# A change to a kernel

A Trainium2 kernel in raw Bass. Each change is traced through the code before it is run; then its result is given, and at the end why.

## The inputs

From the reference program:

~~~python
kernel_name = 'mk_gnn_preln_d1_gnn_r64_e48b2e'
_drawn_inputs = setup_inputs
def setup_inputs(seed: int=0):
    np.random.seed(seed)
    _w = jnp.asarray
    def _rec_inputs():
        import jax
        import jax.numpy as jnp
        _gk = jax.random.key(seed)
        x = -0.0005121 + 1.001 * jax.random.normal(jax.random.fold_in(_gk, 1), (100000, 64), jnp.float32)
        src = jax.random.randint(jax.random.fold_in(_gk, 2), (25000,), 0, 100000, jnp.int32)
        dst = jax.random.randint(jax.random.fold_in(_gk, 3), (25000,), 0, 100000, jnp.int32)
        _o = jnp.argsort(dst, stable=True)
        src = src[_o]
        dst = dst[_o]
        edge_attr_64 = -6.74381e-05 + 0.999835 * jax.random.normal(jax.random.fold_in(_gk, 11), (25000, 64), jnp.float32)
        return (x, src, dst, edge_attr_64)
    x, src, dst, edge_attr_64 = _rec_inputs()
    def _L0_gnn_setup():
        import jax, jax.numpy as jnp
        import numpy as np
        N_NODES = 50000
        N_EDGES = 1250000
        D_NODE = 64
        D_EDGE = 64
        M_OUT = 64
        U_OUT = 64
        key = jax.random.key(seed)
        k1, k2, k3, k4, k5, k6 = jax.random.split(key, 6)
        H = jax.random.normal(k1, (N_NODES, D_NODE), dtype=jnp.float32)
        Xe = jax.random.normal(k2, (N_EDGES, D_EDGE), dtype=jnp.float32)
        id_Xe = jax.random.randint(k3, (2, N_EDGES), 0, N_NODES, dtype=jnp.int64)
        M_W = jax.random.normal(k4, (M_OUT, D_NODE + D_EDGE), dtype=jnp.float32) * 0.05
        M_b = jnp.zeros((M_OUT,), dtype=jnp.float32)
        U_W = jax.random.normal(k5, (U_OUT, D_NODE + M_OUT), dtype=jnp.float32) * 0.05
        U_b = jnp.zeros((U_OUT,), dtype=jnp.float32)
        return {'H': H, 'Xe': Xe, 'id_Xe': id_Xe, 'M_W': M_W, 'M_b': M_b, 'U_W': U_W, 'U_b': U_b}
    _L0_gnn_all = _L0_gnn_setup()
    _L0_gnn_in = {k: v for k, v in _L0_gnn_all.items() if k in ('M_W', 'M_b', 'U_W', 'U_b')}
    del _L0_gnn_all
    return {'x': x, 'src': src, 'dst': dst, 'edge_attr_64': edge_attr_64, 'L0_gnn_M_W': _L0_gnn_in['M_W'], 'L0_gnn_M_b': _L0_gnn_in['M_b'], 'L0_gnn_U_W': _L0_gnn_in['U_W'], 'L0_gnn_U_b': _L0_gnn_in['U_b']}
def setup_inputs(seed=0):
    import zlib
    import numpy as np
    out = dict(_drawn_inputs(seed))
    spreads = {'L0_gnn_M_b': (0.0, 0.741), 'L0_gnn_U_b': (0.0, 0.1)}
    factors = {}
    for name, (base, spread) in spreads.items():
        noise = np.random.default_rng([zlib.crc32(name.encode()), seed]).standard_normal(out[name].shape)
        drawn = base * np.exp(spread * noise) if base else spread * noise
        out[name] = jnp.asarray(drawn.astype(out[name].dtype))
    for name, factor in factors.items():
        out[name] = (out[name] * factor).astype(out[name].dtype)
    return out
~~~

## The kernel

This version passes the check below. Parts that the changes do not touch are left out, as marked.

~~~python
import concourse.bass as bass
from concourse import mybir
from concourse.alu_op_type import AluOpType as ALU
from contextlib import ExitStack
F32 = mybir.dt.float32
I32 = mybir.dt.int32
ACT = mybir.ActivationFunctionType
AX = mybir.AxisListType
P = 128
D = 64
EPS = 1e-5
def gnn_kernel(nc, x, src, dst, edge_attr, M_W, M_b, U_W, U_b, out):
    N = x.shape[0]
    E = src.shape[0]
    G = 8
    GROUP = 2 * P
    CHUNK = G * GROUP
    CHUNKS = N // CHUNK
    HEAD = N - CHUNKS * CHUNK
    HEAD_G = HEAD // GROUP
    HEAD_P = (HEAD - HEAD_G * GROUP) // 2
    R = 2 * G
    HALF = R // 2 * D
    NX = 4
    PAIRS = CHUNKS // 2
    assert CHUNKS % NX == 0 and HEAD % 2 == 0
    J = 8
    BLOCK = P * J
    BLOCKS = -(-E // BLOCK)
    REST_P = (E - (BLOCKS - 1) * BLOCK) // J
    LAG = 3
    assert REST_P * J == E - (BLOCKS - 1) * BLOCK and BLOCKS % 2 == 1 and LAG % 2 == 1
    assert PAIRS - 1 + 2 == BLOCKS and (BLOCKS - LAG - 2) % 2 == 0
    HALF_AT, NODE_AT, YW = 2 * D, 2 * D + 1, 2 * D + 4
    WINDOW = 112
    TILES = -(-E // P)
    FAR = 1 << 20
    FINE = 200
    COARSE = E // FINE
    Q = (CHUNKS + 1) * G // 4
    assert COARSE * FINE == E and COARSE <= P and Q <= P
    ctx = ExitStack()
    with ctx:
        def sb(name, shape, dt=F32):
            return ctx.enter_context(nc.sbuf_tensor(name, shape, dt))
        given = []
        def sem(name, n=0):
            s = ctx.enter_context(nc.semaphore(name))
            if n:
                given.append((s, n))
            return s
        def over(s, n):
            return n + sum(g for t, g in given if t is s)
        messages = nc.dram_tensor("messages", [BLOCKS * BLOCK, YW], F32, kind="Internal").ap()
        table = nc.dram_tensor("table", [(CHUNKS + 1) * CHUNK, D], F32, kind="Internal").ap()
        first_dram = nc.dram_tensor("first_dram", [4 * Q], I32, kind="Internal").ap()
# ... lines 57 to 65 left out
        MH, ME, UH, UZ = range(4)
# ... lines 67 to 101 left out
        res = [sb(f"res{k}", [P, R, D]) for k in range(2)]
        src_all = sb("src_all", [P, BLOCKS, J], I32)
        dst_all = sb("dst_all", [P, BLOCKS, J], I32)
        half_i = sb("half_i", [P, BLOCKS, J], I32)
        odd_i = sb("odd_i", [P, BLOCKS, J], I32)
        number_all = sb("number_all", [P, BLOCKS, J, 2])
        side_all = sb("side_all", [P, BLOCKS, J, 2])
        src_i = [sb(f"src_i{k}", [P, J], I32) for k in range(2)]
        side = [sb(f"side{k}", [P, J, 2]) for k in range(2)]
# ... lines 111 to 133 left out
        bank = [ctx.enter_context(nc.psum_tensor(f"bank{k}", [P, 512], F32)) for k in range(8)]
# ... lines 135 to 222 left out
        def node_rows(t, begin):
            return t[bass.ds(begin, CHUNK), :].rearrange("(g p i) d -> p g (i d)", g=G, i=2)
        def by_group(tile):
            return tile[:].rearrange("p (g i) d -> p g (i d)", i=2)
        def spread(stat, n):
            return stat[:].unsqueeze(2).to_broadcast([P, n, D])
        def pair_of(tile, q):
            return tile[:, 2 * q:2 * q + 2, :].rearrange("p i d -> p (i d)")
        def edges(i, m):
            return 2 * i + m, m % 2, i + m // 2
        def chunk(i, m):
            return NX * i + m, m
        def turns(i, m):
            return i + m // NX
        def before(i, m):
            return 2 * i + m // 2
        def chunk_begin(i, m):
            return 0 if isinstance(i, int) and NX * i + m == CHUNKS else HEAD + (NX * i + m) * CHUNK
        def wait_alone(engine, s, value):
            engine.wait_ge(s, value)
            engine.sem_inc(went, 1)
        def both_ways(engine, fast, slow):
            engine.wait_ge(general_ready, 1)
            unfits = engine.value_load(general[0:1, 0:1], min_val=0, max_val=1)
            with engine.If(unfits == 0):
                fast()
            with engine.Else():
                slow()
        def blocks_alone(engine, step):
            with engine.Fori(0, (BLOCKS - LAG) // 2) as i:
                for k in range(2):
                    step(*edges(i, LAG + k))
        def pairs(engine, pair, windows):
            def block_of(i, m):
                there = windows and not (isinstance(i, int) and LAG + 2 * i + m // 2 >= BLOCKS)
                return edges(i, LAG + m // 2) if there else None
            pair(0, 0, block_of(0, 0), edges(0, LAG - 1) if windows else None, windows)
            loops = (BLOCKS - LAG - 1) // 2
            with engine.Fori(0, loops) as i:
                for m in (2, 4):
                    pair(i, m, block_of(i, m), block_of(i, m - 2), windows)
            for j in range(2 * loops + 1, PAIRS):
                pair(0, 2 * j, block_of(0, 2 * j), block_of(0, 2 * j - 2), windows)
            pair(0, CHUNKS, None, None, windows)
        block = ctx.enter_context(nc.Block())
        @block.sync
        def _(sp):
            for s, n in given:
                sp.sem_inc(s, n)
            def by_edge(dram, b, n, m=P):
                return dram[b * BLOCK:b * BLOCK + n * m * J].rearrange("(b p j) -> p b j", p=m, j=J)
            def load_edges(b, k, t, n=P):
                if t is not None:
                    wait_alone(sp, e_turned, b - 1)
                sp.dma_start(ea[k][:n, :, :], edge_attr[bass.ds(b * BLOCK, n * J), :].rearrange("(p j) d -> p j d", j=J)).then_inc(ea_loaded[k], 16)
            def load_numbers(dram, tile, k):
                b, n = ((0, LAG), (LAG, BLOCKS - 1 - LAG))[k]
                sp.dma_start(tile[:, b:b + n, :], by_edge(dram, b, n)).then_inc(index_loaded[k], 16)
                if k == 1:
                    sp.dma_start(tile[:REST_P, BLOCKS - 1:BLOCKS, :], by_edge(dram, BLOCKS - 1, 1, REST_P)).then_inc(index_loaded[1], 16)
            def load_x(n):
                sp.dma_start(by_group(xs[n]), node_rows(x, HEAD + n * CHUNK)).then_inc(x_loaded[n], 16)
# ... lines 285 to 316 left out
            def load_windows(i, m):
                n, _ = chunk(i, m)
                _, starts = nc.values_load_multi_w_load_instructions(first_row[0:1, bass.ds(n * G, G)], engines=[sp.engine], min_val=0, max_val=E,
                                                                           skip_runtime_bounds_check_because="they count edges: 0 to E")
                if isinstance(i, int) and n == CHUNKS:
                    slots = (BLOCKS // 2 + 1, BLOCKS // 2)
                else:
                    slots = i + (m // 2 + 1) // 2 + 1, i + (m // 2 + 2) // 2
# ... lines 325 to 329 left out
            def fast():
                def edges_and_windows(i, m, next_block, last):
                    if next_block:
                        b, k, t = next_block
                        load_edges(b, k, t, REST_P if last else P)
                    load_windows(i, m)
                    load_windows(i, m + 1)
                sp.wait_ge(bias_rows, 16 * 2 * NX)
                loops = (BLOCKS - 1 - LAG - 2) // 2 - 1
                load_windows(0, 0)
                load_edges(*edges(0, LAG + 1))
                load_windows(0, 1)
                with sp.Fori(0, loops) as i:
                    for m in (2, 4):
                        edges_and_windows(i, m, edges(i, LAG + 1 + m // 2), False)
                for j in range(2 * loops + 1, PAIRS):
                    b = LAG + 1 + j
                    edges_and_windows(0, 2 * j, edges(0, b) if b < BLOCKS else None, b == BLOCKS - 1)
                load_windows(0, CHUNKS)
            def slow():
                load_edges(*edges(0, LAG + 1))
                with sp.Fori(0, (BLOCKS - LAG - 3) // 2) as i:
                    for k in range(2):
                        load_edges(*edges(i, LAG + 2 + k))
                for b in range(LAG + 2 + 2 * ((BLOCKS - LAG - 3) // 2), BLOCKS):
                    load_edges(*edges(0, b), REST_P if b == BLOCKS - 1 else P)
                sp.wait_ge(bias_ready, 1)
                for c in range(CHUNKS + 1):
                    sp.dma_start(table[c * CHUNK:(c + 1) * CHUNK, :].rearrange("(p r) d -> p (r d)", p=P), node_bias[:]).then_inc(table_filled, 16)
                sp.wait_ge(ys_stored[0], over(ys_stored[0], 16 * (BLOCKS // 2 + 1)))
                sp.wait_ge(ys_stored[1], over(ys_stored[1], 16 * (BLOCKS // 2)))
                sp.wait_ge(table_filled, 16 * (CHUNKS + 1))
                sp.dma_start(yt[:], messages[0:P, :]).then_inc(y_loaded, 16)
                with sp.Fori(1, TILES) as t:
                    wait_alone(sp, t_written, 16 * t)
                    sp.dma_start(yt[:], messages[bass.ds(t * P, P), :]).then_inc(y_loaded, 16)
                sp.wait_ge(t_written, 16 * TILES)
                sp.wait_ge(bias_rows, 16 * 2 * NX)
                def load_table(i, m):
                    n, _ = chunk(i, m)
                    wait_alone(sp, pre_ready, over(pre_ready, 2 * (n - 3)))
                    sp.dma_start(win[m % NX][:, :, 0:2 * D], node_rows(table, chunk_begin(i, m))).then_inc(win_loaded[m % NX], 16)
                with sp.Fori(0, CHUNKS // NX) as i:
                    for m in range(NX):
                        load_table(i, m)
                load_table(0, CHUNKS)
            both_ways(sp, fast, slow)
        @block.gpsimd
        def _(pool):
            nc.gpsimd.memset(src_all[:], 0).then_inc(index_cleared, 1)
            nc.gpsimd.memset(dst_all[:], FAR).then_inc(index_cleared, 1)
            nc.gpsimd.memset(weight_in[:], 0.0).then_inc(weight_cleared, 1)
            nc.gpsimd.iota(column[:], pattern=[[1, P]], base=0, channel_multiplier=0, allow_small_or_imprecise_dtypes=True).then_inc(const_ready, 1)
            nc.gpsimd.iota(row[:], pattern=[[0, 1]], base=0, channel_multiplier=1, allow_small_or_imprecise_dtypes=True).then_inc(const_ready, 1)
            nc.gpsimd.iota(begin_i[:], pattern=[[GROUP, 5]], base=HEAD, channel_multiplier=4 * GROUP).then_inc(plan_const, 1)
            nc.gpsimd.iota(allowed_i[:], pattern=[[0, 2]], base=0, channel_multiplier=1).then_inc(plan_const, 1)
            def gather_begin(b, k, t, used=True):
                if used:
                    wait_alone(pool, gathered[k], 16 * J * t)
                nc.gpsimd.tensor_copy(src_i[k][:], src_all[:, b, :] if isinstance(b, int) else src_all[:, bass.ds(b, 1), :].rearrange("p b j -> p (b j)")).then_inc(src_ready, 1)
                if used:
                    wait_alone(pool, g_centred, b - 1)
                wait_alone(pool, src_ready, b + 1)
            def gather_rows(b, k, t, columns=range(J)):
                for j in columns:
                    pool.indirect_dma_start(out=xg[k][:, j, :], out_offset=None, in_=x[:, :],
                                            in_offset=bass.IndirectOffsetOnAxis(ap=src_i[k][:, j:j + 1], axis=0)).then_inc(gathered[k], 16)
            def gather(b, k, t, used=True):
                gather_begin(b, k, t, used)
                gather_rows(b, k, t)
            pool.wait_ge(index_loaded[0], 32)
            gather(*edges(0, 0), False)
            nc.gpsimd.iota(slot[:], pattern=[[P, G], [1, P]], base=0, channel_multiplier=0, allow_small_or_imprecise_dtypes=True).then_inc(const_ready, 1)
            gather(*edges(0, 1), False)
            pool.wait_ge(coarse_ready, 1)
            for s in range(5):
                pool.indirect_dma_start(out=fine[:Q, s, :], out_offset=None, in_=dst.rearrange("(r c) -> r c", c=FINE),
                                        in_offset=bass.IndirectOffsetOnAxis(ap=coarse_i[:Q, s:s + 1], axis=0)).then_inc(fine_loaded, 16)
            gather(*edges(0, 2))
            pool.wait_ge(index_loaded[1], 64)
            gather(*edges(0, LAG))
            def scale(i, m):
                n, _ = chunk(i, m)
                pool.wait_ge(n_rdev, n + 1)
                nc.gpsimd.tensor_tensor(xc[m % 2][:], xc[m % 2][:], spread(rdev[m % 2], R), ALU.mult).then_inc(n_h, 1)
            def add_rows(i, m):
                pool.wait_ge(odd_relu, over(odd_relu, before(i, m) + 1))
                nc.gpsimd.tensor_tensor(res[1][:, G:R, :], res[1][:, G:R, :], xs[m % NX][:, G:R, :], ALU.add).then_inc(odd_added, 1)
            def pair(i, m, b, prev, windows):
                begins, ends = isinstance(i, int) and m == 0, isinstance(i, int) and m == CHUNKS
                gathers = b and not (isinstance(i, int) and b[0] == BLOCKS - 1)
                if gathers:
                    later = edges(i, LAG + 1 + m // 2)
                    gather_begin(*later)
                    gather_rows(*later, range(J - 2))
                if not begins:
                    scale(i, m)
                if gathers:
                    gather_rows(*later, range(J - 2, J))
                if not begins:
                    add_rows(i, m - 1)
                if not begins and not ends:
                    scale(i, m + 1)
            def slow():
                alone = BLOCKS - LAG - 1
                with pool.Fori(0, alone // 2) as i:
                    for k in range(2):
                        gather(*edges(i, LAG + 1 + k))
                gather(*edges(0, BLOCKS - 1))
                nc.gpsimd.memset(t_old[:], 0.0).then_inc(t_cleared, 1)
                pool.wait_ge(t_cleared, 1)
                with pool.Fori(0, TILES) as t:
                    wait_alone(pool, y_read, t + 1)
                    pool.indirect_dma_start(out=t_old[:], out_offset=None, in_=table[:, :],
                                            in_offset=bass.IndirectOffsetOnAxis(ap=read_i[:], axis=0),
                                            bounds_check=N - 1, oob_is_err=False).then_inc(t_read, 16)
                    wait_alone(pool, t_summed, t + 1)
                    wait_alone(pool, y_write, t + 1)
                    pool.indirect_dma_start(out=table[:, :], out_offset=bass.IndirectOffsetOnAxis(ap=write_i[:], axis=0),
                                            in_=t_new[:], in_offset=None,
                                            bounds_check=N - 1, oob_is_err=False).then_inc(t_written, 16)
                pairs(pool, pair, False)
            both_ways(pool, lambda: pairs(pool, pair, True), slow)
        @block.vector
        def _(dve):
            dve.wait_ge(const_ready, 2)
            nc.vector.tensor_scalar(ident[:], column[:], row[:], None, ALU.is_equal).then_inc(ident_ready, 1)
            nc.vector.memset(eps_t[:], EPS).then_inc(ident_ready, 1)
            nc.vector.memset(ones[:], 1.0).then_inc(ident_ready, 1)
            nc.vector.tensor_scalar(below[:], column[:], row[:], None, ALU.is_lt).then_inc(ident_ready, 1)
            for k in range(2):
                nc.vector.memset(hit[k][:], 1.0).then_inc(ident_ready, 1)
                nc.vector.memset(ys[k][:], 0.0).then_inc(ident_ready, 1)
            nc.vector.memset(base[:], float(HEAD // 2)).then_inc(n_base, 1)
            nc.vector.memset(unfit[:], 0.0).then_inc(ident_ready, 1)
            dve.wait_ge(ident_ready, 9)
            steps = []
            def step(instruction):
                steps.append(instruction.then_inc(plan_step, 1))
                dve.wait_ge(plan_step, len(steps))
            def number_blocks(b, n):
                part = slice(b, b + n)
                step(nc.vector.tensor_single_scalar(half_i[:, part, :], dst_all[:, part, :], 1, ALU.logical_shift_right))
                step(nc.vector.tensor_single_scalar(odd_i[:, part, :], dst_all[:, part, :], 1, ALU.bitwise_and))
                step(nc.vector.tensor_copy(number_all[:, part, :, 0:1], half_i[:, part, :].unsqueeze(3)))
                step(nc.vector.tensor_copy(number_all[:, part, :, 1:2], dst_all[:, part, :].unsqueeze(3)))
                step(nc.vector.tensor_scalar(side_all[:, part, :, 0:1], odd_i[:, part, :].unsqueeze(3), -1.0, 1.0, ALU.mult, ALU.add))
                nc.vector.tensor_copy(side_all[:, part, :, 1:2], odd_i[:, part, :].unsqueeze(3)).then_inc(numbers_ready, 1)
            def edge_sum(b, k, t):
                dve.wait_ge(gathered[k], 16 * J * (t + 1))
                nc.vector.tensor_reduce(total_g[:], xg[k][:], AX.X, ALU.add).then_inc(g_total, 1)
            def edge_centre(b, k, t):
                dve.wait_ge(g_total, b + 1)
                dve.wait_ge(h_turned, over(h_turned, b))
                nc.vector.scalar_tensor_tensor(out=hg[:], in0=spread(total_g, J), scalar=-1.0 / D, in1=xg[k][:],
                                               op0=ALU.mult, op1=ALU.add).then_inc(g_centred, 1)
            def edge_variance(b, k, t):
                dve.wait_ge(g_squared, b + 1)
                nc.vector.tensor_reduce(var_g[:], sqg[:], AX.X, ALU.add).then_inc(g_var, 1)
            def edge_inverse(b, k, t):
                dve.wait_ge(g_dev, b + 1)
                nc.vector.reciprocal(rdev_g[:], dev_g[:]).then_inc(g_rdev, 1)
            def edge_scale(b, k, t):
                dve.wait_ge(g_rdev, b + 1)
                nc.vector.tensor_tensor(hg[:], hg[:], spread(rdev_g, J), ALU.mult).then_inc(g_h, 1)
            def edge_norm(b, k, t):
                for part in (edge_sum, edge_centre, edge_variance, edge_inverse, edge_scale):
                    part(b, k, t)
# ... lines 498 to 530 left out
            def sum_rows(i, m):
                n, _ = chunk(i, m)
                dve.wait_ge(x_loaded[m % NX], 16 * (turns(i, m) + 1))
                nc.vector.tensor_reduce(total[:], xs[m % NX][:], AX.X, ALU.add).then_inc(n_total, 1)
            def centre(i, m):
                n, _ = chunk(i, m)
                dve.wait_ge(n_total, n + 1)
                dve.wait_ge(n_turned, over(n_turned, 2 * n - 2))
                nc.vector.scalar_tensor_tensor(out=xc[m % 2][:], in0=spread(total, R), scalar=-1.0 / D, in1=xs[m % NX][:],
                                               op0=ALU.mult, op1=ALU.add).then_inc(n_centred, 1)
            def find_hits(i, m):
                n, _ = chunk(i, m)
                odd = isinstance(i, int) and n == CHUNKS
                dve.wait_ge(win_loaded[m % NX], 16 * G * (turns(i, m) + 1))
                dve.wait_ge(pre_ready, over(pre_ready, 2 * n - 2))
                dve.wait_ge(n_base, n + 1)
                nc.vector.scalar_tensor_tensor(out=hit[m % 2][:WINDOW], in0=slot[:WINDOW], scalar=0.0 if odd else base[:WINDOW, 0:1],
                                               in1=win[m % NX][:WINDOW, :, HALF_AT:HALF_AT + 1].to_broadcast([WINDOW, G, P]),
                                               op0=ALU.add, op1=ALU.is_equal).then_inc(hit_ready, 1)
            def move_base(i, m):
                n, _ = chunk(i, m)
                dve.wait_ge(hit_ready, n + 1)
                nc.vector.tensor_scalar(base[:], base[:], float(CHUNK // 2), None, ALU.add).then_inc(n_base, 1)
            def variance(i, m):
                n, _ = chunk(i, m)
                dve.wait_ge(n_squared, n + 1)
                nc.vector.tensor_reduce(var[:], sq[:], AX.X, ALU.add).then_inc(n_var, 1)
            def inverse(i, m):
                n, _ = chunk(i, m)
                dve.wait_ge(n_dev, n + 1)
                dve.wait_ge(n_h, over(n_h, n - 1))
                nc.vector.reciprocal(rdev[m % 2][:], dev[:]).then_inc(n_rdev, 1)
            def finish(i, m):
                n, k = chunk(i, m)[0], m % 2
                dve.wait_ge(stored[k], over(stored[k], 16 * before(i, m)))
                for h in range(2 - k):
                    dve.wait_ge(pre_ready, over(pre_ready, 2 * n + h + 1))
                    half = slice(h * G, (h + 1) * G)
                    nc.vector.scalar_tensor_tensor(out=res[k][:, half, :], in0=pre[k][h][:].rearrange("p (r d) -> p r d", d=D),
                                                   scalar=0.0, in1=xs[m % NX][:, half, :], op0=ALU.max, op1=ALU.add).then_inc(odd_ready if k else even_ready, 1)
            def invert_scale(n):
                inverse(0, n)
                dve.wait_ge(n_rdev, n + 1)
                nc.vector.tensor_tensor(xc[n][:], xc[n][:], spread(rdev[n], R), ALU.mult).then_inc(n_h, 1)
            plan()
            dve.wait_ge(index_loaded[0], 32)
            number_blocks(0, LAG)
            dve.wait_ge(weight_turned, 1)
            nc.vector.tensor_copy(weight[:].rearrange("p w c -> p (w c)"), pa[:, :]).then_inc(weight_ready, 1)
            edge_norm(*edges(0, 0))
            sum_rows(0, 0)
            centre(0, 0)
            variance(0, 0)
            invert_scale(0)
            edge_norm(*edges(0, 1))
            plan_end()
            sum_rows(0, 1)
            centre(0, 1)
            dve.wait_ge(unfit_counted, 1)
            nc.vector.tensor_scalar(general[:], pre[1][1][0:1, 0:1], 1.0, None, ALU.min).then_inc(general_ready, 1)
            edge_sum(*edges(0, 2))
            edge_centre(*edges(0, 2))
            variance(0, 1)
            edge_variance(*edges(0, 2))
            dve.wait_ge(index_loaded[1], 64)
            number_blocks(LAG, BLOCKS - LAG)
            edge_inverse(*edges(0, 2))
            edge_scale(*edges(0, 2))
            invert_scale(1)
            dve.wait_ge(const_ready, 3)
            def pair(i, m, b, prev, windows):
                begins, ends = isinstance(i, int) and m == 0, isinstance(i, int) and m == CHUNKS
                if not begins:
                    sum_rows(i, m)
                if b:
                    edge_sum(*b)
                if not begins:
                    centre(i, m)
                if b:
                    edge_centre(*b)
                if windows and not begins:
                    find_hits(i, m - 1)
                if not begins:
                    variance(i, m)
                if b:
                    edge_variance(*b)
                if windows and not begins:
                    move_base(i, m - 1)
                if not begins:
                    finish(i, m - 2)
                    inverse(i, m)
                if not begins and not ends:
                    sum_rows(i, m + 1)
                if b:
                    edge_inverse(*b)
                if not begins and not ends:
                    centre(i, m + 1)
                if b:
                    edge_scale(*b)
                if not begins:
                    finish(i, m - 1)
                if not begins and not ends:
                    variance(i, m + 1)
                if windows:
                    find_hits(i, m)
                if not begins and not ends:
                    inverse(i, m + 1)
                if windows and not ends:
                    move_base(i, m)
                if ends:
                    finish(i, m)
            def slow():
                dve.wait_ge(node_bias_loaded, 16)
                nc.vector.tensor_copy(node_bias[:].rearrange("p (r d) -> p r d", d=D),
                                      node_bias_row[:].unsqueeze(1).to_broadcast([P, R, D])).then_inc(bias_ready, 1)
                blocks_alone(dve, edge_norm)
                with dve.Fori(0, TILES) as t:
                    dve.wait_ge(y_loaded, 16 * t + 16)
                    nc.vector.tensor_copy(dcol[:], yt[:, NODE_AT:NODE_AT + 1].to_broadcast([P, P])).then_inc(y_cols, 1)
                    nc.vector.tensor_copy(read_i[:], yt[:, NODE_AT:NODE_AT + 1]).then_inc(y_read, 1)
                    dve.wait_ge(y_rows, t + 1)
                    nc.vector.tensor_scalar(same[:], pa[:, 0:P], yt[:, NODE_AT:NODE_AT + 1], None, ALU.is_equal).then_inc(y_same, 1)
                    dve.wait_ge(y_same, t + 1)
                    nc.vector.tensor_tensor(earlier[:], same[:], below[:], ALU.mult).then_inc(y_earlier, 1)
                    dve.wait_ge(y_earlier, t + 1)
                    nc.vector.tensor_reduce(n_before[:], earlier[:], AX.X, ALU.add).then_inc(y_before, 1)
                    dve.wait_ge(y_before, t + 1)
                    nc.vector.tensor_scalar(at_f[:], n_before[:], 0.0, float(FAR), ALU.is_gt, ALU.mult).then_inc(y_at, 1)
                    dve.wait_ge(y_at, t + 1)
                    nc.vector.tensor_tensor(write_i[:], at_f[:], yt[:, NODE_AT:NODE_AT + 1], ALU.add).then_inc(y_write, 1)
                    dve.wait_ge(y_sum, t + 1)
                    dve.wait_ge(t_read, 16 * t + 16)
                    nc.vector.tensor_tensor(t_half[:], pb[:, 0:D], t_old[:], ALU.add).then_inc(t_halfway, 1)
                    dve.wait_ge(t_halfway, t + 1)
                    nc.vector.tensor_tensor(t_new[:], pb[:, D:2 * D], t_half[:], ALU.add).then_inc(t_summed, 1)
                pairs(dve, pair, False)
            both_ways(dve, lambda: pairs(dve, pair, True), slow)
        @block.scalar
        def _(act):
            act.wait_ge(ident_ready, 9)
            act.wait_ge(bias_loaded, 32)
            def edge_square(b, k, t):
                act.wait_ge(g_centred, b + 1)
                nc.scalar.activation(sqg[:], hg[:], ACT.Square, scale=D ** -0.5).then_inc(g_squared, 1)
            def edge_features(b, k, t):
                act.wait_ge(e_turned, b + 1)
                nc.scalar.copy(eaT[:], pa[:, :]).then_inc(eaT_ready, 1)
            def edge_deviation(b, k, t):
                act.wait_ge(g_var, b + 1)
                nc.scalar.activation(dev_g[:], var_g[:], ACT.Sqrt, bias=eps_t[:]).then_inc(g_dev, 1)
            def edge_relu(b, k, t):
                act.wait_ge(h_turned, over(h_turned, b + 1))
                nc.scalar.activation(hgT[:], pa[:, :], ACT.Relu).then_inc(hgT_ready, 1)
            def edge_message(b, k, t):
                act.wait_ge(g_msg, b + 1)
                nc.scalar.activation(msgT[:], pa[:, :], ACT.Relu, bias=msg_bias[:]).then_inc(msgT_ready, 1)
            def edge_numbers(b, k, t):
                act.wait_ge(numbers_ready, 1 if isinstance(b, int) and b < LAG else 2)
                act.wait_ge(ys_stored[k], over(ys_stored[k], 16 * t))
                nc.scalar.copy(ys[k][:, :, HALF_AT:NODE_AT + 1], number_all[:, bass.ds(b, 1), :, :].rearrange("p b j c -> p (b j) c")).then_inc(g_number, 1)
                nc.scalar.copy(side[k][:], side_all[:, bass.ds(b, 1), :, :].rearrange("p b j c -> p (b j) c")).then_inc(g_side, 1)
            def edge_rows(b, k, t, s):
                if s == 0:
                    act.wait_ge(g_update, b + 1)
                    act.wait_ge(g_side, b + 1)
                for j in range(J):
                    done = nc.scalar.activation(ys[k][:, j, s * D:(s + 1) * D], pb[:, j * D:(j + 1) * D], ACT.Identity, scale=side[k][:, j, s:s + 1])
                done.then_inc(ys_ready, 1)
            def edge_store(b, k, t):
                act.wait_ge(ys_ready, over(ys_ready, 2 * b + 2))
                act.wait_ge(g_number, b + 1)
                act.dma_start(messages[bass.ds(b * BLOCK, BLOCK), :].rearrange("(p j) d -> p j d", j=J), ys[k][:]).then_inc(ys_stored[k], 16)
            def edge_copies(b, k, t):
                for part in (edge_features, edge_square, edge_deviation, edge_relu, edge_message):
                    part(b, k, t)
                edge_numbers(b, k, t)
                for s in range(2):
                    edge_rows(b, k, t, s)
                edge_store(b, k, t)
            def square(i, m):
                n, _ = chunk(i, m)
                act.wait_ge(n_centred, n + 1)
                act.wait_ge(n_var, over(n_var, n))
                nc.scalar.activation(sq[:], xc[m % 2][:], ACT.Square, scale=D ** -0.5).then_inc(n_squared, 1)
            def deviation(i, m):
                n, _ = chunk(i, m)
                act.wait_ge(n_var, over(n_var, n + 1))
                nc.scalar.activation(dev[:], var[:], ACT.Sqrt, bias=eps_t[:]).then_inc(n_dev, 1)
            def relu(i, m):
                n, _ = chunk(i, m)
                act.wait_ge(pre_ready, over(pre_ready, 2 * (n - 1)))
                for h in range(2):
                    act.wait_ge(n_turned, over(n_turned, 2 * n + h + 1))
                    nc.scalar.activation(hT[m % 2][:, h, :], turned[h][:], ACT.Relu).then_inc(hT_ready, 1)
            def last_relu(i, m):
                n, _ = chunk(i, m)
                act.wait_ge(stored[1], over(stored[1], 16 * before(i, m)))
                act.wait_ge(pre_ready, over(pre_ready, 2 * n + 2))
                nc.scalar.activation(res[1][:, G:R, :], pre[1][1][:].rearrange("p (r d) -> p r d", d=D), ACT.Relu).then_inc(odd_relu, 1)
            def store(i, m):
                n, _ = chunk(i, m)
                if m % 2:
                    act.wait_ge(odd_ready, over(odd_ready, before(i, m) + 1))
                    act.wait_ge(odd_added, before(i, m) + 1)
                else:
                    act.wait_ge(even_ready, over(even_ready, 2 * before(i, m) + 2))
                act.dma_start(node_rows(out, chunk_begin(i, m)), by_group(res[m % 2])).then_inc(stored[m % 2], 16)
                if not (isinstance(i, int) and n + NX > CHUNKS):
                    act.dma_start(by_group(xs[m % NX]), node_rows(x, chunk_begin(i, m + NX))).then_inc(x_loaded[m % NX], 16)
            b0, b1, b2 = (edges(0, b) for b in range(LAG))
            edge_features(*b0)
            edge_square(*b0)
            edge_deviation(*b0)
            edge_relu(*b0)
            square(0, 0)
            deviation(0, 0)
            edge_message(*b0)
            edge_square(*b1)
            edge_deviation(*b1)
            edge_features(*b1)
            edge_relu(*b1)
            edge_numbers(*b0)
            edge_rows(*b0, 0)
            edge_rows(*b0, 1)
            edge_store(*b0)
            edge_message(*b1)
            edge_numbers(*b1)
            relu(0, 0)
            square(0, 1)
            edge_rows(*b1, 0)
            edge_square(*b2)
            deviation(0, 1)
            edge_rows(*b1, 1)
            edge_deviation(*b2)
            edge_store(*b1)
            edge_features(*b2)
            edge_relu(*b2)
            def pair(i, m, b, prev, windows):
                begins, ends = isinstance(i, int) and m == 0, isinstance(i, int) and m == CHUNKS
                if begins and windows:
                    edge_square(*b)
                    edge_deviation(*b)
                    edge_message(*prev)
                    edge_features(*b)
                    edge_relu(*b)
                    edge_numbers(*prev)
                    edge_rows(*prev, 0)
                    edge_rows(*prev, 1)
                    edge_store(*prev)
                    edge_message(*b)
                    return
                if not begins:
                    square(i, m)
                if prev:
                    edge_numbers(*prev)
                if b:
                    edge_square(*b)
                if prev:
                    edge_rows(*prev, 0)
                if not begins:
                    deviation(i, m)
                    relu(i, m - 1)
                    store(i, m - 2)
                if b:
                    edge_deviation(*b)
                if prev:
                    edge_rows(*prev, 1)
                if not begins and not ends:
                    square(i, m + 1)
                if b:
                    edge_features(*b)
                if prev:
                    edge_store(*prev)
                if b:
                    edge_relu(*b)
                if not begins:
                    last_relu(i, m - 1)
                if not begins and not ends:
                    deviation(i, m + 1)
                if not begins:
                    relu(i, m)
                    store(i, m - 1)
                if b:
                    edge_message(*b)
            def store_odd():
                act.wait_ge(even_ready, over(even_ready, 2 * (CHUNKS // 2) + 2))
                act.dma_start(out[0:HEAD_G * GROUP, :].rearrange("(g p i) d -> p g (i d)", g=HEAD_G, i=2),
                              by_group(res[0])[:, 0:HEAD_G, :]).then_inc(stored[0], 16)
                act.dma_start(out[HEAD_G * GROUP:HEAD, :].rearrange("(p i) d -> p (i d)", i=2),
                              by_group(res[0])[:HEAD_P, HEAD_G, :]).then_inc(stored[0], 16)
                act.wait_ge(stored[0], over(stored[0], 16 * (CHUNKS // 2 + 2)))
                act.wait_ge(stored[1], over(stored[1], 16 * (CHUNKS // 2)))
            def fast():
                pairs(act, pair, True)
                store_odd()
            def slow():
                edge_message(*b2)
                edge_numbers(*b2)
                edge_rows(*b2, 0)
                edge_rows(*b2, 1)
                edge_store(*b2)
                blocks_alone(act, edge_copies)
                pairs(act, pair, False)
                store_odd()
            both_ways(act, fast, slow)
        @block.tensor
        def _(pe):
            pe.wait_ge(ident_ready, 9)
            pe.wait_ge(plan_cols, 1)
            nc.tensor.transpose(pb[:, 0:COARSE], dcol[:COARSE, :], ident[:COARSE, :COARSE]).then_inc(plan_turned, 1)
            pe.wait_ge(weight_loaded, 16 * 8)
            for w in range(4):
                last = nc.tensor.transpose(pa[:, w * P:(w + 1) * P], weight_in[:, w, :], ident[:])
            last.then_inc(weight_turned, 1)
            pe.wait_ge(weight_ready, 1)
            pe.wait_ge(coarse_ready, 1)
            def edge_turn_features(b, k, t):
                pe.wait_ge(ea_loaded[k], 16 * (t + 1))
                pe.wait_ge(msgT_ready, over(msgT_ready, b))
                for q in range(J // 2):
                    done = nc.tensor.transpose(pa[:, q * P:(q + 1) * P], pair_of(ea[k], q), ident[:])
                done.then_inc(e_turned, 1)
            def edge_turn_rows(b, k, t):
                pe.wait_ge(g_h, b + 1)
                pe.wait_ge(eaT_ready, b + 1)
                for q in range(J // 2):
                    done = nc.tensor.transpose(pa[:, q * P:(q + 1) * P], pair_of(hg, q), ident[:])
                done.then_inc(h_turned, 1)
            def edge_message(b, k, t):
                pe.wait_ge(hgT_ready, b + 1)
                nc.tensor.matmul(pa[:, :], weight[:, MH, :], hgT[:], start=True, stop=False)
                nc.tensor.matmul(pa[:, :], weight[:, ME, :], eaT[:], start=False, stop=True).then_inc(g_msg, 1)
            def edge_update(b, k, t):
                pe.wait_ge(msgT_ready, over(msgT_ready, b + 1))
                pe.wait_ge(ys_ready, over(ys_ready, 2 * b))
                for q in range(J // 2):
                    done = nc.tensor.matmul(pb[:, q * P:(q + 1) * P], msgT[:, q * P:(q + 1) * P], weight[:, UZ, :], start=True, stop=True)
                done.then_inc(g_update, 1)
            def edge_products(b, k, t):
                for part in (edge_turn_features, edge_turn_rows, edge_message, edge_update):
                    part(b, k, t)
            def turn_rows(i, m):
                n, _ = chunk(i, m)
                pe.wait_ge(n_h, over(n_h, n + 1))
                for h in range(2):
                    pe.wait_ge(hT_ready, over(hT_ready, 2 * n - 1 + h))
                    for q in range(G // 2):
                        done = nc.tensor.transpose(turned[h][:, q * P:(q + 1) * P], pair_of(xc[m % 2], h * G // 2 + q), ident[:])
                    done.then_inc(n_turned, 1)
            def products(i, m, windows):
                n, _ = chunk(i, m)
                if windows:
                    pe.wait_ge(hit_ready, n + 1)
                else:
                    pe.wait_ge(win_loaded[m % NX], 16 * (turns(i, m) + 1))
                for h in range(2):
                    pe.wait_ge(hT_ready, over(hT_ready, 2 * n + h + 1))
                    if m % 2:
                        read = (odd_ready, odd_relu)[h]
                        pe.wait_ge(read, over(read, before(i, m)))
                    else:
                        pe.wait_ge(even_ready, over(even_ready, 2 * before(i, m) - 1 + h))
                    for q in range(G // 2):
                        g = h * G // 2 + q
                        part = pre[m % 2][h][:, q * P:(q + 1) * P]
                        nc.tensor.matmul(part, hT[m % 2][:, h, q * P:(q + 1) * P], weight[:, UH, :], start=True, stop=False)
                        if windows:
                            done = nc.tensor.matmul(part, hit[m % 2][:WINDOW + 1, g, :], win[m % NX][:WINDOW + 1, g, 0:2 * D], start=False, stop=True)
                        else:
                            done = nc.tensor.matmul(part, ident[:], win[m % NX][:, g, 0:2 * D], start=False, stop=True)
                    done.then_inc(pre_ready, 1)
            edge_products(*edges(0, 0))
            turn_rows(0, 0)
            edge_turn_features(*edges(0, 1))
            edge_turn_rows(*edges(0, 1))
            edge_message(*edges(0, 1))
            pe.wait_ge(unfit_ready, 1)
            nc.tensor.matmul(pre[1][1][0:1, 0:1], unfit_sum[:], ones[:], start=True, stop=True).then_inc(unfit_counted, 1)
            edge_update(*edges(0, 1))
            edge_turn_features(*edges(0, 2))
            edge_turn_rows(*edges(0, 2))
            turn_rows(0, 1)
            edge_message(*edges(0, 2))
            edge_update(*edges(0, 2))
            def pair(i, m, b, prev, windows):
                begins, ends = isinstance(i, int) and m == 0, isinstance(i, int) and m == CHUNKS
                if b:
                    edge_turn_features(*b)
                if not begins:
                    products(i, m - 1, windows)
                if b:
                    edge_turn_rows(*b)
                if not begins:
                    turn_rows(i, m)
                if b:
                    edge_message(*b)
                products(i, m, windows)
                if b:
                    edge_update(*b)
                if not begins and not ends:
                    turn_rows(i, m + 1)
            def slow():
                blocks_alone(pe, edge_products)
                with pe.Fori(0, TILES) as t:
                    pe.wait_ge(y_cols, t + 1)
                    nc.tensor.transpose(pa[:, 0:P], dcol[:], ident[:]).then_inc(y_rows, 1)
                    pe.wait_ge(y_same, t + 1)
                    nc.tensor.matmul(pb[:, 0:2 * D], same[:], yt[:, 0:2 * D], start=True, stop=True).then_inc(y_sum, 1)
                pairs(pe, pair, False)
            both_ways(pe, lambda: pairs(pe, pair, True), slow)
_INS = ["x", "src", "dst", "edge_attr_64", "L0_gnn_M_W", "L0_gnn_M_b", "L0_gnn_U_W", "L0_gnn_U_b"]
def kernel(**inputs):
    import numpy as _np
    import concourse.bacc as _bacc
    from concourse.bass_utils import run_bass_kernel_spmd as _run
    nc = _bacc.Bacc("TRN2", target_bir_lowering=False, num_devices=1)
    arrays, args = {}, []
    for name in _INS:
        a = _np.ascontiguousarray(inputs[name])
        arrays[f"in_{name}"] = a
        args.append(nc.dram_tensor(f"in_{name}", a.shape, mybir.dt.from_np(a.dtype), kind="ExternalInput").ap())
    out = nc.dram_tensor("out_dram", inputs["x"].shape, F32, kind="ExternalOutput").ap()
    gnn_kernel(nc, *args, out)
    r = _run(nc, [arrays], core_ids=[0])
    return r.results[0]["out_dram"]
~~~

## The check

Each version is built for the chip and then run in the instruction-level simulator with its race detector on. The run must end, and the outputs must be finite and agree with the reference within bounds. A version can fail by a data race, a semaphore race, a deadlock, NaN or inf, wrong values, a read of memory that it has not written, or a refusal by the build. The simulator fills memory that was never written with NaN and refuses most reads of bytes that still belong to an earlier tile.

## Change 1, to the kernel above

~~~diff
--- before.py
+++ after.py
@@ -621,20 +621,19 @@
                     inverse(i, m)
                 if not begins and not ends:
                     sum_rows(i, m + 1)
+                    centre(i, m + 1)
                 if b:
                     edge_inverse(*b)
                 if not begins and not ends:
-                    centre(i, m + 1)
+                    variance(i, m + 1)
                 if b:
                     edge_scale(*b)
                 if not begins:
                     finish(i, m - 1)
                 if not begins and not ends:
-                    variance(i, m + 1)
+                    inverse(i, m + 1)
                 if windows:
                     find_hits(i, m)
-                if not begins and not ends:
-                    inverse(i, m + 1)
                 if windows and not ends:
                     move_base(i, m)
                 if ends:
@@ -779,39 +778,41 @@
                     edge_store(*prev)
                     edge_message(*b)
                     return
-                if not begins:
-                    square(i, m)
                 if prev:
                     edge_numbers(*prev)
+                if not begins:
+                    square(i, m)
+                    relu(i, m - 1)
                 if b:
                     edge_square(*b)
                 if prev:
                     edge_rows(*prev, 0)
                 if not begins:
                     deviation(i, m)
-                    relu(i, m - 1)
-                    store(i, m - 2)
                 if b:
                     edge_deviation(*b)
                 if prev:
                     edge_rows(*prev, 1)
-                if not begins and not ends:
-                    square(i, m + 1)
+                if not begins:
+                    store(i, m - 2)
                 if b:
                     edge_features(*b)
                 if prev:
                     edge_store(*prev)
-                if b:
-                    edge_relu(*b)
                 if not begins:
                     last_relu(i, m - 1)
                 if not begins and not ends:
+                    square(i, m + 1)
+                if b:
+                    edge_relu(*b)
+                if not begins:
+                    relu(i, m)
+                if not begins and not ends:
                     deviation(i, m + 1)
-                if not begins:
-                    relu(i, m)
+                if b:
+                    edge_message(*b)
+                if not begins:
                     store(i, m - 1)
-                if b:
-                    edge_message(*b)
             def store_odd():
                 act.wait_ge(even_ready, over(even_ready, 2 * (CHUNKS // 2) + 2))
                 act.dma_start(out[0:HEAD_G * GROUP, :].rearrange("(g p i) d -> p g (i d)", g=HEAD_G, i=2),
@@ -914,21 +915,20 @@
             edge_update(*edges(0, 2))
             def pair(i, m, b, prev, windows):
                 begins, ends = isinstance(i, int) and m == 0, isinstance(i, int) and m == CHUNKS
+                if not begins:
+                    products(i, m - 1, windows)
                 if b:
                     edge_turn_features(*b)
-                if not begins:
-                    products(i, m - 1, windows)
-                if b:
-                    edge_turn_rows(*b)
-                if not begins:
-                    turn_rows(i, m)
-                if b:
                     edge_message(*b)
-                products(i, m, windows)
-                if b:
-                    edge_update(*b)
                 if not begins and not ends:
                     turn_rows(i, m + 1)
+                if b:
+                    edge_turn_rows(*b)
+                if not begins:
+                    turn_rows(i, m)
+                if b:
+                    edge_update(*b)
+                products(i, m, windows)
             def slow():
                 blocks_alone(pe, edge_products)
                 with pe.Fori(0, TILES) as t:
~~~

### Trace

1. The diff, hunk by hunk.
 - Vector `pair`: `centre(i, m+1)` moves before `edge_inverse`, `variance(i, m+1)` before `edge_scale`, `inverse(i, m+1)` before `find_hits(i, m)`. Buffers, among others: `total`, `xc`, `var`, `rdev`, `dev`; semaphores, among others: `n_total`, `n_centred`, `n_var`, `n_rdev`.
 - Scalar `pair`: `edge_numbers(prev)` goes first, `relu(i, m-1)` directly after `square(i, m)`, `store(i, m-2)` after `edge_rows(prev, 1)`, `square(i, m+1)` after `last_relu`, `edge_relu` after that, `relu(i, m)` before `deviation(i, m+1)`, `edge_message` before `store(i, m-1)`.
 - Tensor `pair`: `products(i, m-1)` first, then `edge_turn_features`, `edge_message`, `turn_rows(i, m+1)`, `edge_turn_rows`, `turn_rows(i, m)`, `edge_update`, `products(i, m)`. Banks `pa`, `pb`, `turned`, `pre`.

2. Tensor order for an edge block b. `edge_message` waits `pe.wait_ge(hgT_ready, b + 1)`. `hgT_ready` is incremented only by the Scalar `edge_relu`, once per block. That instruction first waits `h_turned` for b + 1, and `h_turned` is incremented, any `given` credit apart, only at the end of `edge_turn_rows`. Does any earlier call in the new order run `edge_turn_rows` for the same b?

3. First trip. The fast path calls `pair(0, 0, block_of(0, 0), ...)`, and `block_of(0,0)` gives `edges(0, 3)`, so b = 3. The preamble on Tensor has run `edge_turn_rows` for blocks 0, 1 and 2, which leaves three actual `h_turned` increments, plus whatever `given` credit exists. The credit is cancelled by `over`, which adds the same given amount to the wait. With m = 0, begins is true, so `products(i, m-1)` is skipped. `edge_turn_features(3)` runs: its wait on `ea_loaded[1]` for 32 is for edge rows, and `msgT_ready` for 3 needs three edge messages from Scalar.

4. `msgT_ready` at 3: Scalar's `pair(0, 0)` emits `edge_square(b)`, `edge_deviation(b)`, then `edge_message(prev)` for block 2. `edge_square(3)` needs `g_centred` 4, which Vector's `edge_centre(3)` supplies after `gathered[1]` reaches 256 and `h_turned` reaches 3; both can be met. `edge_deviation(3)` needs `g_var` 4 from Vector, also met. `edge_message(2)` needs `g_msg` 3 from the Tensor preamble. So `edge_turn_features(3)` does complete, and `e_turned` reaches 4.

5. Next on Tensor is `edge_message(3)`, which waits `hgT_ready` 4. Preamble `edge_relu` calls on Scalar cover `b0`, `b1`, `b2`, giving three. The fourth is `edge_relu(3)` in the begins branch, preceded by `act.wait_ge(h_turned, over(h_turned, 4))`. The only fourth increment is `edge_turn_rows(3)`, placed after `edge_message(3)` in the same Tensor stream. Could a credit on `hgT_ready` release it? The wait is bare, without `over`, while every semaphore with a credit whose uses are printed is read through `over`; a start value would also spoil `edge_message` for block 0, which would read `hgT` before it is written. The declaration lies in the left-out lines.

6. Can reordering on Tensor help? The Trainium skill's page on TensorE says only weight loads are pulled ahead of matmuls in flight, with matmuls kept in program order. `pe.wait_ge` is a separate blocking instruction in the stream, and the transposes of `edge_turn_rows(3)` follow it. So Tensor waits on Scalar, and Scalar waits on a transpose that Tensor has not reached.

7. The slow path: `pairs(pe, pair, False)` passes no block, so that cycle is absent there. There `turn_rows(i, m+1)` precedes `turn_rows(i, m)`: for m = 2 in trip 0 it waits `n_h` 4. Pool's `scale(i, m+1)` comes after `add_rows(i, m-1)`, which awaits `odd_relu` from `last_relu`, needing `pre_ready` from `products(0, 1)`, already first. Vector's `inverse(0, 3)` needs `dev` from Scalar's `deviation(0, 3)`, which follows `relu(0, 2)`, and that waits `n_turned` 6. Only four increments come from chunks 0 and 1; chunk 2's two come after the stuck `turn_rows(0, 3)`. So this order also closes a cycle, on either path.

8. The Vector moves: `centre(i, m+1)` waits `n_turned` for 2(m+1) - 2 = 2m, satisfied by chunks up to m-1, so it does not need chunk m turned. `variance(i, m+1)` needs `square(i, m+1)`, which on Scalar follows `last_relu(i, m-1)` and `edge_features(b)`; these require products of m-1 and the feature transposes, not `edge_scale(b)`. No separate cycle shows here.

9. On Scalar, `edge_numbers(prev)` and `relu(i, m-1)` move earlier; `relu` still waits `pre_ready` and `n_turned`, so its `hT` and `turned` accesses stay guarded. `edge_message` before `store(i, m-1)` keeps its `g_msg` wait.

10. Weighing: the stall at `edge_message(3)` is met in the first `pair` call, on every schedule, since both waits sit in program order on their own engines. The turned-rows cycle in step 7 would follow in the loop. No access before the stall loses its wait, so a race is not expected to come first. The forecast is a deadlock, with Tensor held on `hgT_ready` and Scalar on `h_turned`.

Verdict before the run: it deadlocks (chance of passing: 2 in 100).

### Result

The version deadlocked.

~~~text
DeadlockException: Deadlock detected!
simulate(): machine quiescent with 16 timeline(s) still parked — deadlock:
  Core 0: PE waits for ACT, ACT waits for PE.
  The program has branches, so an instruction said to be still to come may never run.
  Core 0: PE is stuck at I-4425 (Matmult, kernel.py:862): hgT_ready (Sem148) is 3 and must be >= 4. ACT I-3277 (Activation, kernel.py:682) would add 1, but ACT is stuck at it; 5 more instructions would add to it.
  Core 0: ACT is stuck at I-3277 (Activation, kernel.py:682): h_turned (Sem146) is 4 and must be >= 5. PE I-4432 (Matmult, kernel.py:858) would add 1, but comes 6 instructions after I-4425, where PE is stuck; 5 more instructions would add to it.
  Core 0: DVE is stuck at I-2522 (TensorScalarPtr, kernel.py:484): h_turned (Sem146) is 4 and must be >= 5. PE I-4432 (Matmult, kernel.py:858) would add 1, but comes 6 instructions after I-4425, where PE is stuck; 5 more instructions would add to it.
  Core 0: PL is stuck at I-2006 (TensorTensor, kernel.py:4
~~~

## Trying a fix

Steps 2 and 5 found it: PE's line reads `hgT_ready` 3 against 4, ACT's reads `h_turned` 4 against 5, DVE shares the latter, PL's is cut. `edge_turn_rows(*b)` must precede `edge_message(*b)`. Step 7's cycle is cured too: `turn_rows(i, m)` must precede `turn_rows(i, m + 1)`.

~~~diff
--- before.py
+++ after.py
@@ -920,11 +920,11 @@
                 if b:
                     edge_turn_features(*b)
+                    edge_turn_rows(*b)
+                if not begins:
+                    turn_rows(i, m)
+                if b:
                     edge_message(*b)
                 if not begins and not ends:
                     turn_rows(i, m + 1)
-                if b:
-                    edge_turn_rows(*b)
-                if not begins:
-                    turn_rows(i, m)
                 if b:
                     edge_update(*b)
~~~

Block rows now precede their message, and chunk m is turned before m + 1. `turn_rows(i, m + 1)` before `products(i, m)` needs Scalar's `deviation(i, m + 1)`, whose predecessors need only `products(i, m - 1)` and chunk m's rows. `edge_update` needs `edge_message`, likewise free of `products(i, m)`. `turned`, `hT`, `pa` and `pb` keep their waits. The remaining risk is a window-load wait in the left-out lines, which likely counts earlier products only; a pass is expected. Chance of passing: 91 in 100.

The patched version passed the check.

The pass confirms that the patch cures the stall; it was not run on a chip. The second reorder was not tested alone. Given up are the early `edge_message(*b)` and `turn_rows(i, m + 1)` ahead of `turn_rows(i, m)`; the other moves stay. The forecast's "need only" is too narrow: `edge_relu(*b)`, before `deviation(i, m + 1)`, also needs the block's rows. Its remark on window loads guessed at left-out lines.

## Why change 1 failed

The rule comes from the code: each engine's stream is taken in order, and a wait holds all that follows it. If a wait cannot pass without an instruction of the same stream, be it directly or through other engines, that instruction has to stand before the wait. Before the change `edge_turn_rows(*b)` and `turn_rows(i, m)` stood ahead of `edge_message(*b)`, and `turn_rows(i, m + 1)` came last.

A chip would hang too. The Trainium skill's debugging page names an unsatisfiable set of semaphore waits as a cause of hangs, and its TensorE page keeps matmuls in program order apart from early weight loads.

The trace in hindsight. Steps 2 and 5 decided it. One detail of step 6 does not match the message: it calls `pe.wait_ge` a separate blocking instruction, but the message shows this wait on the Matmult itself. The conclusion stands, since the transposes behind it are held all the same. The credit doubt in step 5 rested partly on a guess about the left-out declarations; the result settles it, since `hgT_ready` stands at 3 after three blocks, so it carries no credit, while `h_turned` at 4 carries one. Step 7's second cycle was not reached, as the run stalled first, so only the printed code bears it out. Step 8 did not follow the moved `inverse`.

To carry over. When calls are reordered within one engine's stream, take every wait of the moved calls and of the calls that they passed, and follow it back through the other engines to the instructions that it cannot pass without. Check that each of these that lies in the reordered stream still stands before the wait.
